# A change to a kernel

A Trainium2 kernel in raw Bass. Each change is traced through the code before it is run; then its result is given, and at the end why.

## The inputs

From the reference program:

~~~python
kernel_name = 'mk_hybrid_d1_jaxref_r4_4eb8dd'
~~~

The reference program's inputs, by name, type and shape:

~~~text
L0_attn_a_x: float32 [4, 1024, 256]
L0_attn_a_Wq: float32 [256, 256]
L0_attn_a_Wk: float32 [256, 256]
L0_attn_a_Wv: float32 [256, 256]
L0_attn_a_Wo: float32 [256, 256]
L0_attn_b_w_qkv: float32 [768, 256]
L0_attn_b_w_fc: float32 [256, 256]
L0_attn_b_b_fc: float32 [256]
L0_attn_b_gamma: float32 [256]
L0_attn_b_beta: float32 [256]
L0_ffn_norm_scale: float32 [256]
L0_ffn_gate_w: float32 [256, 8]
L0_ffn_gate_b: float32 [8]
L0_ffn_mlp1_w: float32 [8, 256, 1024]
L0_ffn_mlp1_b: float32 [8, 1024]
L0_ffn_mlp2_w: float32 [8, 512, 256]
L0_ffn_mlp2_b: float32 [8, 256]
~~~

## The kernel

This version passes the check below. Parts that the changes do not touch are left out, as marked.

~~~python
from contextlib import ExitStack
import concourse.bass as bass
from concourse import mybir
F32 = mybir.dt.float32
BF16 = mybir.dt.bfloat16
I32 = mybir.dt.int32
ALU = mybir.AluOpType
ACT = mybir.ActivationFunctionType
AX = mybir.AxisListType
P = 128
B, S, D = 4, 1024, 256
T = B * S
NT = T // P
# ... lines 14 to 16 left out
HG = 4
# ... lines 18 to 20 left out
ROUND = 1.5 * 2 ** 23
NEG = -1e30
# ... lines 23 to 28 left out
E, I = 8, 512
KI = I // P
LIMIT, ALPHA = 7.0, 1.702
MT = 2 * T // P + E - 1
SLOTS = MT * P
def paired(eng, count, body, lead=1):
# ... lines 35 to 59 left out
class Mem:
    def __init__(self, nc, ctx, tag="", spent=None, whole=None):
        self.nc, self.ctx, self.tag, self.spent, self.whole = nc, ctx, tag, spent, whole
    def sb(self, name, shape, dt=F32):
        return self.ctx.enter_context(self.nc.sbuf_tensor(self.tag + name, shape, dt))
    def ps(self, name, shape, dt=F32):
        return self.ctx.enter_context(self.nc.psum_tensor(self.tag + name, shape, dt))
    def sem(self, name):
        s = self.ctx.enter_context(self.nc.semaphore(self.tag + name))
        if self.spent is not None:
            assert s.num not in [t.num for t in self.spent], "a spent semaphore is used again"
            self.spent.append(s)
        return s
    def pool_dma_sem(self, name):
        return self.whole.enter_context(self.nc.semaphore(self.tag + name))
# ... lines 75 to 82 left out
def project_qkv(nc, mem, g, x_dram, qk_dram):
# ... lines 84 to 107 left out
    with nc.Block() as block:
        @block.sync
        def _(sp):
# ... lines 111 to 114 left out
            def step(c, s, first, last):
# ... lines 116 to 142 left out
        def _(pool):
            pads = g["V"][:, :, :, :, :].rearrange("p u k h c -> p (u k h) c")
            pool.memset(pads[:, :, DK:PAD], 0.0).then_inc(pad_done, 1)
            pool.wait_ge(pad_done, 1)
            pool.memset(pads[:, :, DK:DK + 1], 1.0)
            def step(c, s, first, last):
                for m in range(4):
                    slot = m % 2
                    pool.wait_ge(mid_done, 4 * c + m + 1)
                    pool.tensor_tensor(part[:, m, 2], rest[:, slot], part[:, m, 1],
                                       ALU.subtract).then_inc(lo_done, 1)
            paired(pool, CH, step)
        @block.scalar
        def _(act):
# ... lines 157 to 160 left out
            def step(c, s, first, last):
                act.wait_ge(t_done, c + 1)
                act.copy(nT[:, s, 1, :], p_t[:, 1, :]).then_inc(nT1_done, 1)
                for m in range(4):
                    slot = m % 2
# ... lines 166 to 178 left out
        def _(dve):
            def statistics(c, s):
                for t in range(4):
                    last = dve.bn_stats(stats[:, t, :], tile_of(g["X"], c * 4 + t))
# ... lines 183 to 193 left out
                    last = dve.tensor_scalar(n[:, s, t, :], tile_of(g["X"], c * 4 + t), mv[:, s, t, 0:1],
                                             rstd[:, s, t:t + 1], ALU.subtract, ALU.mult)
# ... lines 196 to 202 left out
            def step(c, s, first, last):
# ... lines 204 to 210 left out
                for m in range(4):
                    slot = m % 2
# ... lines 213 to 231 left out
        def _(pe):
            pe.wait_ge(w_in, 48)
            def step(c, s, first, last):
# ... lines 235 to 261 left out
RING = 3
# ... lines 263 to 270 left out
def sn_items():
    items = []
    for pair in range(HG // 2):
        hs = (2 * pair, 2 * pair + 1)
        for qb in range(2):
            w = (qb + 1) * P
            items.append(([(h, qb, 0, w, j * w) for j, h in enumerate(hs)], hs, w, qb))
        for qb in range(2, QB):
# ... lines 279 to 281 left out
        for qb in range(4, QB):
# ... lines 283 to 291 left out
def attend_a(nc, mem, g, qk_dram, o_dram):
    items = sn_items()
    NI = len(items)
    AHEAD = 10
    steps = st_steps()
    NS = len(steps)
    assert NI % RING == 1 and NS % RING == 0
    ends = [max(i for i, st in enumerate(steps) if st[0] == kb) + 1 for kb in range(QB)]
    Kst, Qst, kq_in = g["Kst"], g["Qst"], g["kq_in"]
# ... lines 301 to 306 stand in the diff
    mT = mem.sb("mT", [MROWS * HG * QB, P], BF16)
    p_st = mem.ps("p_st", [P, RING, 512])
    p_sn = mem.ps("p_sn", [P, RING, 512])
# ... lines 310 to 316 stand in the diff
    o_copied = [mem.sem(f"o_c{c}") for c in range(2)]
    o_out = [mem.sem(f"o_out{c}") for c in range(2)]
# ... lines 319 to 323 left out
    with nc.Block() as block:
        @block.sync
        def _(sp):
            def load_v(u, s):
                sp.dma_start(Vst[:, s], g["V"][:, bass.ds(u, 1)].rearrange("p u k h c -> p (u k) (h c)")
                             ).then_inc(v_in, 16)
# ... lines 330 to 338 left out
            def step(u, s):
                if not (isinstance(u, int) and u >= U - 2):
# ... lines 341 to 349 left out
                    sp.wait_ge(v_in, 16 * (u + 2))
                    sp.nop(nofuse=True)
                    load_v(u + 2, (s + 2) % 3)
                if not (isinstance(u, int) and u == U - 1):
                    max_rows(u + 1, (s + 1) % 3)
# ... lines 355 to 360 stand in the diff
                for kb in range(QB):
                    pool.wait_ge(exp_done, NS * u + ends[kb])
                    diag = weights(kb, slice(0, HG), kb * P, (kb + 1) * P)
                    pool.nop(nofuse=True)
                    pool.affine_select(out=diag, in_=diag, compare_op=ALU.is_ge, fill=0.0, base=0,
                                       pattern=[[0, HG], [1, P]], channel_multiplier=-1).then_inc(mask_done, 1)
            paired(pool, U, step)
        @block.scalar
        def _(act):
# ... lines 370 to 378 left out
            def step(u, s):
                first = is_first(u)
                for i, (kb, h, n, a, b) in enumerate(steps):
                    act.wait_ge(st_done, NS * u + i + 1)
                    if not (first and kb < 2):
                        used = kb - 1 if kb < 6 else kb - 3
                        act.wait_ge(pv_done, QB * u + used)
                    act.activation(weights(kb, slice(h, h + n), a, b),
                                   p_st[:, i % RING, 0:n * (b - a)].rearrange("p (n w) -> p n w", n=n),
                                   ACT.Exp, scale=DK ** -0.5).then_inc(exp_done, 1)
# ... lines 389 to 402 left out
        def _(dve):
            def maxima_row(u, s):
# ... lines 405 to 415 stand in the diff
                dve.tensor_tensor(mx[:, :, 4:8], mx[:, :, 4:8], mx[:, :, 8:12], ALU.max).then_inc(mx_step, 1)
                dve.wait_ge(mx_step, 4 * u + 1)
                dve.tensor_scalar(mpart[:, 0], mx[:, :, 0:8], -1.0, None, ALU.mult).then_inc(mx_step, 1)
                dve.wait_ge(mx_step, 4 * u + 2)
                dve.scalar_tensor_tensor(out=mrest[:, :, :], in0=mx[:, :, 0:8], scalar=-1.0, in1=mpart[:, 0],
                                         op0=ALU.mult, op1=ALU.subtract).then_inc(mx_step, 1)
                dve.wait_ge(mx_step, 4 * u + 3)
# ... lines 423 to 428 stand in the diff
        def _(pe):
            def scores_by_query(u, s, k):
                segments, hs, w, place = items[k]
                if k == 0:
                    pe.wait_ge(kq_in, LOADS * (u + 1))
                if k >= RING or not is_first(u):
                    pe.wait_ge(sn_read, NI * u + k + 1 - RING)
                if k == MT_ITEM + RING and not is_first(u):
                    pe.wait_ge(mT_done, u)
                if k == MT_ITEM and not is_first(u):
# ... lines 439 to 445 stand in the diff
                        mm = pe.matmul(p_sn[:, (s + k) % RING, col + kw - P:col + kw], g["identb"][:, :], g["maskb"][:, :],
                                       start=False, stop=True, skip_group_check=True)
                mm.then_inc(sn_done, 1)
            def maxima_by_row(u, s):
                pe.wait_ge(mp_done, u + 1)
                pe.transpose(turned_maxima(s), mpart[:, :, :, :].rearrange("p r h q -> p (r h q)"),
                             g["identb"][:, :]).then_inc(mr_done, 1)
            def scores_by_key(u, s, i):
                kb, h0, n, a, b = steps[i]
                if not (is_first(u) and i < RING):
                    pe.wait_ge(exp_done, NS * u + i + 1 - RING)
# ... lines 457 to 479 left out
            work = []
# ... lines 481 to 491 left out
            def step(u, s):
# ... lines 493 to 495 left out
                count = NI if left >= 2 else NI - AHEAD if left == 1 else 0
# ... lines 497 to 518 left out
def project_out(nc, mem, g, o_dram):
# ... lines 520 to 531 left out
        mem.sem(s) for s in ("rows_d", "rec_d", "on_d", "onT_d", "t_d", "px_d", "x_d", "st_d"))
    with nc.Block() as block:
        @block.sync
        def _(sp):
            sp.dma_start(wo[:, :, :], g["WoT"].rearrange("(k p) n -> p k n", p=P)).then_inc(w_in, 16)
            def step(j, s, first, last):
                if not first:
                    sp.wait_ge(rows_done, j - 1)
                src = o_dram[bass.ds((j // QB) * HG, HG), :, bass.ds((j % QB) * P, P)]
                sp.dma_start(Ot[:, s], src.rearrange("u p t -> p u t")).then_inc(o_in[s], 16)
                if s == 1:
                    e, k = j // (NT // E), (j // 2) % 2
                    sp.dma_start(g["w1"][:, bass.ds(e, 1), bass.ds(k, 1), :].rearrange("p e k n -> p (e k n)"),
                                 g["mlp1"][bass.ds(e, 1), bass.ds(k * P, P), :].rearrange("e p n -> p (e n)")
                                 ).then_inc(g["w_in"], 16)
                    sp.dma_start(g["w2"][:, bass.ds(e, 1), bass.ds(2 * k, 2), :].rearrange("p e k n -> p (e k) n"),
                                 g["mlp2"][bass.ds(e, 1), bass.ds(2 * k * P, 2 * P), :]
                                 .rearrange("e (k p) n -> p (e k) n", p=P)).then_inc(g["w_in"], 16)
            paired(sp, NT, step)
        @block.tensor
        def _(pe):
# ... lines 553 to 564 left out
            def step(j, s, first, last):
# ... lines 566 to 581 left out
        def _(act):
            def step(j, s, first, last):
                act.wait_ge(t_done, j + 1)
                act.copy(OnT[:, s, :], p_t[:, s, 0:D]).then_inc(onT_done, 1)
            paired(act, NT, step)
        @block.vector
        def _(dve):
            def add(j, s):
                dve.wait_ge(px_done, j + 1)
                x = tile_of(g["X"], j)
                dve.tensor_tensor(x, p_x[:, s, 0:D], x, ALU.add).then_inc(x_done, 1)
            def step(j, s, first, last):
# ... lines 594 to 615 left out
def scale_rows(nc, mem, g, t_dram, acc):
# ... lines 617 to 626 left out
    c_in, chain, roots, n_done, t_done, added, tp_done, tT_done, l_done, x_out = (
        mem.sem(s) for s in ("c_in", "chain", "roots", "n_d", "t_d", "added", "tp_d", "tT_d", "l_d", "x_out"))
    t_out = [mem.sem(f"t_out{s}") for s in range(2)]
    with nc.Block() as block:
        @block.sync
# ... lines 632 to 638 stand in the diff
                             t[:, 4 * (c % 2):4 * (c % 2) + 4, :]).then_inc(t_out[c % 2], 16)
                sp.wait_ge(added, 4 * c + 4)
                sp.dma_start(acc[c * 4 * P:(c + 1) * 4 * P, :].rearrange("(t p) d -> p t d", p=P),
                             g["X"][:, 4 * c:4 * c + 4, :]).then_inc(x_out, 16)
            sp.dma_start(acc[T:T + P, :], g["X"][:, 0, :]).then_inc(x_out, 16)
            for s in range(2):
                sp.wait_ge(t_out[s], 16 * (NT // 8))
            sp.wait_ge(x_out, 16 * (NT // 4 + 1))
        @block.scalar
        def _(act):
            for r in range(2):
                act.wait_ge(chain, 1 if r == 0 else 4)
                act.activation(root[:, r, :], var1[:, :], ACT.Sqrt, bias=g["eps"][:, :]).then_inc(roots, 1)
            for j in range(NT):
                act.wait_ge(tp_done, j + 1)
                act.copy(tT[:, j % 2, :], p_t[:, j % 2, 0:D]).then_inc(tT_done, 1)
        @block.vector
        def _(dve):
            count = [0]
            def link(ins):
                count[0] += 1
                ins.then_inc(chain, 1)
                dve.wait_ge(chain, count[0])
            link(dve.tensor_copy(var1[:, :], g["mv"][:, :, 1]))
            dve.wait_ge(roots, 1)
            link(dve.reciprocal(inv[:, 0, :], root[:, 0, :]))
            link(dve.tensor_tensor(var1[:, :], var1[:, :], inv[:, 0, :], ALU.mult))
# ... lines 666 to 672 stand in the diff
                dve.tensor_scalar(n[:, j % 4, :], g["X"][:, j, :], g["mv"][:, j, 0:1],
                                  inv[:, 0, j:j + 1], ALU.subtract, ALU.mult).then_inc(n_done, 1)
            def scale(j):
# ... lines 676 to 679 left out
                dve.scalar_tensor_tensor(out=t[:, j % 8, :], in0=n[:, j % 4, :], scalar=inv[:, 1, j:j + 1],
                                         in1=srep[:, :], op0=ALU.mult, op1=ALU.mult).then_inc(t_done, 1)
            for j in range(0, NT, 2):
                normalise(j)
                normalise(j + 1)
                scale(j)
# ... lines 686 to 692 stand in the diff
                    mm = pe.matmul(p_l[:, bass.ds(E * j, E)], tT[:, s, k * P:(k + 1) * P], gw[:, k, :],
                                   start=(k == 0), stop=(k == KD - 1), skip_group_check=True)
                mm.then_inc(l_done, 1)
            for j in range(NT):
                s = j % 2
                pe.wait_ge(t_done, j + 1)
                if j >= 2:
                    pe.wait_ge(tT_done, j - 1)
                for k in range(KD):
                    mm = pe.transpose(p_t[:, s, k * P:(k + 1) * P],
                                      t[:, j % 8, k * P:(k + 1) * P], g["ident"][:, :])
                mm.then_inc(tp_done, 1)
                if j:
                    logits(j - 1, 1 - s)
            logits(NT - 1, 1)
        @block.gpsimd
        def _(pool):
            for j in range(NT):
                pool.wait_ge(t_done, j + 1)
                x = g["X"][:, j, :]
                pool.tensor_tensor(x, x, n[:, j % 4, :], ALU.add).then_inc(added, 1)
def rank(nc, mem, g, t_dram, w_dram):
# ... lines 715 to 761 stand in the diff
            act.activation(diff[:, 1, :], diff[:, 0, :], ACT.Exp).then_inc(exp_done, 1)
            act.wait_ge(wt_done, 1)
            act.copy(wT[:, :], p_w[0:Q, 0:P]).then_inc(wT_done, 1)
        @block.vector
        def _(dve):
            count = [0]
            def link(ins):
# ... lines 769 to 777 stand in the diff
                link(dve.tensor_reduce(top, L[:, :, :], AX.X, ALU.max))
# ... lines 779 to 886 stand in the diff
    sig = mem.sb("sig", [P, 2, I])
# ... lines 888 to 890 left out
    yb = mem.sb("yb", [P, 2, D])
# ... lines 892 to 898 stand in the diff
    p_l = mem.ps("p_l", [P, 2, I])
    p_t = mem.ps("p_t", [P, 512])
    p_h = mem.ps("p_h", [P, 512])
    p_y = mem.ps("p_y", [P, 2, 512])
    y_out = mem.pool_dma_sem("y_out")
    tp_done, tT_done, g_done, l_done, glu_done, sig_done, lin_done, prod_done, hid_done, hp_done, hT_done, py_done, yb_done, y_done = (
        mem.sem(s) for s in ("tp_d", "tT_d", "g_d", "l_d", "glu_d", "sig_d", "lin_d", "prod_d", "hid_d", "hp_d",
                             "hT_d", "py_d", "yb_d", "y_d"))
    with nc.Block() as block:
        @block.sync
# ... lines 909 to 923 stand in the diff
                    pool.wait_ge(y_out, 16 * j)
                pool.indirect_dma_start(out=acc, out_offset=bass.IndirectOffsetOnAxis(
                    ap=g["result"][:, j:j + 1], axis=0), in_=y[:, j % 2, :], in_offset=None, compute_op=ALU.add
                ).then_inc(y_out, 16)
            for j in range(MT + 4):
                if j < MT:
                    load(j)
                if j >= 4:
                    store(j - 4)
            pool.wait_ge(y_out, 16 * MT)
        @block.tensor
        def _(pe):
            pe.wait_ge(g["w_in"], 2 * 16 * NT // 2)
            def rows(j, s, first):
                pe.wait_ge(xs_in[s], 16 * (j - s) + 32)
# ... lines 939 to 972 left out
            def step(j, s, first, last):
# ... lines 974 to 988 left out
        def _(act):
# ... lines 990 to 997 left out
            def result(j, s, first):
# ... lines 999 to 1003 left out
            def step(j, s, first, last):
# ... lines 1005 to 1018 left out
        def _(dve):
            def result(j, s, e, first):
# ... lines 1021 to 1030 left out
            def step(j, s, first, last):
# ... lines 1032 to 1035 left out
                dve.tensor_tensor(glu[:, s, :], p_g[:, s, :], bias(0), ALU.add).then_inc(g_read, 1)
# ... lines 1037 to 1039 left out
                dve.tensor_tensor(lin[:, s, :], p_l[:, s, :], bias(1), ALU.add).then_inc(l_read, 1)
# ... lines 1041 to 1043 left out
                dve.scalar_tensor_tensor(out=lin[:, s, :], in0=lin[:, s, :], scalar=1.0, in1=glu[:, s, :],
                                         op0=ALU.add, op1=ALU.mult).then_inc(prod_done, 1)
# ... lines 1046 to 1049 left out
                dve.tensor_tensor(hid[:, s, :], lin[:, s, :], sig[:, s, :], ALU.mult).then_inc(hid_done, 1)
                if not (first and s == 0):
                    result(j - 1, 1 - s, even[0] if s == 1 else expert_of(j - 1), isinstance(j, int) and j < 3)
# ... lines 1053 to 1060 stand in the diff
    gam = mem.sb("gam", [P, D])
    bet = mem.sb("bet", [P, D])
# ... lines 1063 to 1080 left out
    w_in, c_in = (mem.sem(s) for s in ("w_in", "c_in"))
    x_in = [mem.sem(f"x_in{c}") for c in range(NT // 4)]
    ww_done, ww_read, w_done, wa_read, wd_read = (mem.sem(s) for s in ("ww_d", "ww_r", "w_d", "wa_r", "wd_r"))
    st_done, mv_done, root_done, inv_done, coef_done = (
        [mem.sem(f"{s}{i}") for i in range(3)] for s in ("st_d", "mv_d", "root_d", "inv_d", "coef_d"))
    n_done, nb_done, xb_done, hn_done, hg_done, x2_done, n2_done, xn_done, t_done = (
        mem.sem(s) for s in ("n_d", "nb_d", "xb_d", "hn_d", "hg_d", "x2_d", "n2_d", "xn_d", "t_d"))
    ns_done, pv_done, vs_done = (mem.sem(s) for s in ("ns_d", "pv_d", "vs_d"))
    s_done, m_done, e_done, rec_done, mul_done, h_done = (
        mem.sem(s) for s in ("s_d", "m_d", "e_d", "rec_d", "mul_d", "h_d"))
# ... lines 1091 to 1107 left out
    with nc.Block() as block:
        @block.sync
        def _(sp):
# ... lines 1111 to 1122 left out
            sp.dma_start(bias[:, :], g["b_fc"].partition_broadcast(P)).then_inc(c_in, 16)
            sp.dma_start(bet[:, :], g["beta"].partition_broadcast(P)).then_inc(c_in, 16)
            sp.dma_start(gam[:, :], g["gamma"].partition_broadcast(P)).then_inc(c_in, 16)
            sp.dma_start(srep[:, :], g["scale"].partition_broadcast(P)).then_inc(c_in, 16)
# ... lines 1127 to 1132 stand in the diff
                sp.dma_start(t_dram[rows, :].rearrange("(t p) d -> p t d", p=P),
                             g["R"][:, 16 + 4 * (c % 4):20 + 4 * (c % 4), :]).then_inc(t_out[c % 2], 16)
                sp.wait_ge(xn_done, 4 * c + 4)
                sp.dma_start(acc[rows, :].rearrange("(t p) d -> p t d", p=P),
                             g["X"][:, 4 * c:4 * c + 4, :]).then_inc(x_out, 16)
            sp.dma_start(acc[T:T + P, :], g["X"][:, 0, :]).then_inc(x_out, 16)
# ... lines 1139 to 1142 left out
        def _(pool):
            def add_bias(j):
                pool.wait_ge(w_done, IT * (j // QB) + 4)
                pool.tensor_tensor(n_of(j), n_of(j), bias[:, :], ALU.add).then_inc(nb_done, 1)
# ... lines 1147 to 1178 left out
        def _(act):
# ... lines 1180 to 1283 left out
        def _(dve):
# ... lines 1285 to 1296 left out
            def coefficients(i, b):
                at = slice(QB * b, QB * (b + 1))
# ... lines 1299 to 1449 left out
        def _(pe):
# ... lines 1451 to 1562 left out
            logits(NT - 2)
def constants(nc, mem, g):
# ... lines 1565 to 1585 stand in the diff
            for name in ("ident", "identb"):
                pool.affine_select(out=g[name][:, :], in_=g[name][:, :], compare_op=ALU.not_equal, fill=1.0, base=0,
# ... lines 1588 to 1604 stand in the diff
    o_dram = nc.dram_tensor("o_rows", [U, P, S], F32).ap()
    t_dram = nc.dram_tensor("t_rows", [T, D], F32).ap()
    w_dram = nc.dram_tensor("pick_weights", [2 * T, 1], F32).ap()
    x_dram = nc.dram_tensor("x_rows", [T + P, D], F32).ap()
    with ExitStack() as whole:
        keep = Mem(nc, whole)
        g["X"] = keep.sb("X", [P, NT, D])
        g["st6"] = keep.sb("st6", [P, NT, 6])
        g["mv"] = keep.sb("mv_all", [P, NT, 2])
        g["mv2"] = keep.sb("mv2_all", [P, NT, 2])
        g["token"] = keep.sb("token", [P, MT], I32)
# ... lines 1616 to 1623 stand in the diff
        spent = []
        def phase(f, tag, *args, **kw):
            with ExitStack() as own:
                f(nc, Mem(nc, own, tag, spent, whole), g, *args, **kw)
# ... lines 1628 to 1636 left out
        g["w1"] = keep.sb("w1", [P, E, KD, 2 * I])
        g["w2"] = keep.sb("w2", [P, E, KI, D])
        phase(project_out, "a3_", o_dram)
        g["xs_in"] = [keep.sem(f"xs_in1_{s}") for s in range(2)]
        with ExitStack() as span:
# ... lines 1642 to 1654 stand in the diff
    c = np.ascontiguousarray
    def by_dim(w):
# ... lines 1657 to 1680 left out
~~~

## The check

Each version is built for the chip and then run in the instruction-level simulator with its race detector on. The run must end, and the outputs must be finite and agree with the reference within bounds. A version can fail by a data race, a semaphore race, a deadlock, NaN or inf, wrong values, a read of memory that it has not written, or a refusal by the build. The simulator fills memory that was never written with NaN and refuses most reads of bytes that still belong to an earlier tile. The race detector takes semaphore waits and drains, with what follows from them, as order. Queue order serves between TensorE's matmuls and transposes, except in the row-tile case below; on another engine it does not order a compute instruction's write after an earlier compute instruction's read, whatever the distance. It also counts as data races, when nothing orders them, two engines on one PSUM bank and 32-partition quadrant, reads included; two matmuls from different row tiles of one tiling mode into one bank and quadrant; and two Pool instructions in which different Q7 cores both read or both write the same 16 partitions, the cores being counted from each operand's start partition. A wait on an engine's compute instruction covers its earlier compute instructions. Most reads of SBUF or PSUM bytes last written under another tensor's name are refused, padding included.

## Change 1, to the kernel above

~~~diff
--- before.py
+++ after.py
@@ -301,6 +301,8 @@
     Vst = mem.sb("Vst", [P, 3, QB, P])
     Pt = mem.sb("Pt", [P, 2, HG, S])
     OT = mem.sb("OT", [P, 2, 512])
+    masked = mem.sb("masked", [P, RING, 512], BF16)
+    causal = mem.sb("causal", [P, 512])
     mx = mem.sb("mx", [P, HG, 12])
     mrest = mem.sb("mrest", [P, HG, QB])
     mpart = mem.sb("mpart", [P, MROWS, HG, QB], BF16)
@@ -310,7 +312,7 @@
     p_o = mem.ps("p_o", [P, 2, 512])
     def turned_maxima(s):
         return p_sn[0:MROWS * HG * QB, (s + MT_ITEM) % RING, :].bitcast(BF16)[:, 4 * P:5 * P]
-    v_in, m_in, ones_done = (mem.sem(s) for s in ("v_in", "m_in", "ones_d"))
+    v_in, m_in, ones_done, zero_done, causal_done = (mem.sem(s) for s in ("v_in", "m_in", "ones_d", "zero_d", "causal_d"))
     sn_done, sn_read, mx_step, mp_done = (mem.sem(s) for s in ("sn_d", "sn_r", "mx_step", "mp_d"))
     mr_done, mT_done = (mem.sem(s) for s in ("mr_d", "mT_d"))
     st_done, exp_done, mask_done, pv_done = (mem.sem(s) for s in ("st_d", "exp_d", "mask_d", "pv_d"))
@@ -355,6 +357,11 @@
             rotating(sp, step)
         @block.gpsimd
         def _(pool):
+            pool.memset(causal[:, :], 0.0).then_inc(zero_done, 1)
+            pool.wait_ge(zero_done, 1)
+            pool.affine_select(out=causal[:, 3 * P:512], in_=causal[:, 3 * P:512], compare_op=ALU.is_ge, fill=NEG, base=0,
+                               pattern=[[-1, P]], channel_multiplier=1).then_inc(causal_done, 1)
+            pool.wait_ge(causal_done, 1)
             pool.memset(Kst[ROWS:P, :, :, :], 1.0).then_inc(ones_done, 1)
             pool.wait_ge(ones_done, 1)
             def step(u, s, first, last):
@@ -405,11 +412,18 @@
                 dve.wait_ge(mr_done, u + 1)
                 dve.tensor_copy(mT[:, :], turned_maxima(s)).then_inc(mT_done, 1)
             def maxima(u, s):
-                for k, (_, hs, w, place) in enumerate(items):
+                for k, (segments, hs, w, place) in enumerate(items):
                     dve.wait_ge(sn_done, NI * u + k + 1)
-                    dve.tensor_reduce(mx[:, hs[0]:hs[-1] + 1, place],
-                                      p_sn[:, (s + k) % RING, 0:w * len(hs)].rearrange("p (h w) -> p h w", w=w),
-                                      AX.X, ALU.max).then_inc(sn_read, 1)
+                    h, qb, k0, kw, col = segments[0]
+                    if kw > 2 * P and k0 + kw == (qb + 1) * P:
+                        dve.nop(nofuse=True)
+                        dve.tensor_tensor_reduce(masked[:, (s + k) % RING, 0:w], p_sn[:, (s + k) % RING, 0:w], causal[:, 512 - w:512],
+                                                 1.0, NEG, ALU.add, ALU.max, mx[:, h, place:place + 1]
+                                                 ).then_inc(sn_read, 1)
+                    else:
+                        dve.tensor_reduce(mx[:, hs[0]:hs[-1] + 1, place],
+                                          p_sn[:, (s + k) % RING, 0:w * len(hs)].rearrange("p (h w) -> p h w", w=w),
+                                          AX.X, ALU.max).then_inc(sn_read, 1)
                     if k == MT_ITEM and not is_first(u):
                         maxima_row(u - 1, s)
                 dve.wait_ge(sn_read, NI * (u + 1))
@@ -423,6 +437,7 @@
                 dve.tensor_copy(mpart[:, 1], mrest[:, :, :]).then_inc(mx_step, 1)
                 dve.wait_ge(mx_step, 4 * u + 4)
                 dve.tensor_tensor(mpart[:, 2], mrest[:, :, :], mpart[:, 1], ALU.subtract).then_inc(mp_done, 1)
+            dve.wait_ge(causal_done, 1)
             rotating(dve, maxima)
             maxima_row(U - 1, U % 3)
         @block.tensor
@@ -439,7 +454,7 @@
                     maxima_by_row(u - 1, s)
                 for h, qb, k0, kw, col in segments:
                     out = p_sn[:, (s + k) % RING, col:col + kw]
-                    diagonal = k0 + kw == (qb + 1) * P
+                    diagonal = k0 + kw == (qb + 1) * P and kw <= 2 * P
                     mm = pe.matmul(out, Qst[0:ROWS, s, h, qb * P:(qb + 1) * P], Kst[0:ROWS, s, h, k0:k0 + kw],
                                    start=True, stop=True, skip_group_check=True)
                     if diagonal:
@@ -632,7 +647,6 @@
         def _(sp):
             sp.dma_start(srep[:, :], g["scale"].partition_broadcast(P)).then_inc(c_in, 16)
             sp.dma_start(gw[:, :, :], g["gate_w"].rearrange("(k p) e -> p k e", p=P)).then_inc(c_in, 16)
-            sp.dma_start(g["gb"][:, :], g["gate_b"].partition_broadcast(P)).then_inc(c_in, 16)
             for c in range(NT // 4):
                 sp.wait_ge(t_done, 4 * c + 4)
                 sp.dma_start(t_dram[c * 4 * P:(c + 1) * 4 * P, :].rearrange("(t p) d -> p t d", p=P),
@@ -666,7 +680,7 @@
             link(dve.tensor_tensor(var1[:, :], var1[:, :], inv[:, 0, :], ALU.mult))
             dve.wait_ge(roots, 2)
             link(dve.reciprocal(inv[:, 1, :], root[:, 1, :]))
-            dve.wait_ge(c_in, 48)
+            dve.wait_ge(c_in, 32)
             def normalise(j):
                 if j >= 4:
                     dve.wait_ge(added, j - 3)
@@ -686,7 +700,7 @@
                 scale(j + 1)
         @block.tensor
         def _(pe):
-            pe.wait_ge(c_in, 48)
+            pe.wait_ge(c_in, 32)
             def logits(j, s):
                 pe.wait_ge(tT_done, j + 1)
                 for k in range(KD):
@@ -715,47 +729,49 @@
     Q = 2 * NT
     QQ = 8
     b1 = g["R"][:, :, :].rearrange("p t d -> p (t d)").rearrange("p (e n) -> p e n", e=E)
+    gb = mem.sb("gb", [P, E])
     L = mem.sb("L", [P, NT, E])
     work = mem.sb("work", [P, NT, E])
-    oh = mem.sb("oh", [P, 2, NT, E])
-    chosen = mem.sb("chosen", [P, 2, NT, E])
+    oh = [mem.sb(f"oh{r}", [P, NT, E]) for r in range(2)]
     best = mem.sb("best", [P, 4, NT])
     picks = mem.sb("picks", [P, E, NT], BF16)
-    so_far = mem.sb("so_far", [P, E, NT], BF16)
+    tot = mem.sb("tot", [P, E, NT])
     cum = mem.sb("cum", [P, E, NT])
-    upto = mem.sb("upto", [P, E + 1])
-    cnt = mem.sb("cnt", [P, 5, E])
+    cnt = mem.sb("cnt", [P, 6, E])
     tiles = mem.sb("tiles", [P, MT, E])
     fslot = mem.sb("fslot", [P, MT])
     slot = mem.sb("slot", [P, Q])
-    slot_tile = mem.sb("slot_tile", [P, Q])
-    slot_row = mem.sb("slot_row", [P, Q])
-    in_row = mem.sb("in_row", [P, 2, QQ, P], BF16)
-    marked = mem.sb("marked", [P, 2, QQ, MT], BF16)
+    whole_tile = mem.sb("whole_tile", [P, Q])
+    slot_tile = mem.sb("slot_tile", [P, Q], BF16)
+    slot_row = mem.sb("slot_row", [P, Q], BF16)
+    in_row = mem.sb("in_row", [P, 2, P, QQ], BF16)
+    in_tile = mem.sb("in_tile", [P, 2, MT, QQ], BF16)
+    marked = mem.sb("marked", [P, 2, 2, MT, QQ], BF16)
     used = mem.sb("used", [P, MT])
-    row = mem.sb("row", [P, 2, MT])
+    row = mem.sb("row", [P, 3, MT])
+    code = mem.sb("code", [P, MT], I32)
     wT = mem.sb("wT", [Q, P])
     diff = mem.sb("diff", [P, 3, NT])
     w = mem.sb("w", [P, 2, NT])
     p_l = g["p_l"]
     p_w = mem.ps("p_w", [P, 512])
-    p_c = mem.ps("p_c", [P, 512])
-    p_e = mem.ps("p_e", [P, 512])
-    p_inv = mem.ps("p_inv", [P, 512])
-    chain, = (mem.sem(s) for s in ("chain",))
-    diff_done, exp_done, picks_done, far_done, counts_done = (
-        mem.sem(s) for s in ("diff_d", "exp_d", "picks_d", "far_d", "cnt_d"))
-    b_in, row_done, mark_done, inv_done, token_done, pick_done = (
-        mem.sem(s) for s in ("b_in", "row_d", "mark_d", "inv_d", "token_d", "pick_d"))
+    p_c = mem.ps("p_c", [P, 2, 512])
+    p_inv = mem.ps("p_inv", [P, 2, MT])
+    c_in, chain = (mem.sem(s) for s in ("c_in", "chain"))
+    diff_done, exp_done, picks_done, counts_done = (mem.sem(s) for s in ("diff_d", "exp_d", "picks_d", "cnt_d"))
+    b_in, tile_done, row_done, inv_done, token_done = (
+        mem.sem(s) for s in ("b_in", "tile_d", "row_d", "inv_d", "token_d"))
     w_done, wt_done, wT_done, w_out = (mem.sem(s) for s in ("w_d", "wt_d", "wT_d", "w_out"))
     with nc.Block() as block:
         @block.sync
         def _(sp):
+            sp.dma_start(gb[:, :], g["gate_b"].partition_broadcast(P)).then_inc(c_in, 16)
             for e in range(E):
                 sp.dma_start(b1[:, e, :], g["mlp1_b"][e, :].partition_broadcast(P)).then_inc(b_in, 16)
             sp.wait_ge(wT_done, 1)
             sp.dma_start(w_dram.rearrange("(q p) o -> q (p o)", p=P), wT[:, :]).then_inc(w_out, 16)
             sp.wait_ge(b_in, 16 * E)
+            sp.wait_ge(w_out, 16)
         @block.scalar
         def _(act):
             act.wait_ge(diff_done, 1)
@@ -769,9 +785,9 @@
                 count[0] += 1
                 ins.then_inc(chain, 1)
                 dve.wait_ge(chain, count[0])
-            dve.memset(upto[:, 0:1], 0.0)
+            dve.wait_ge(c_in, 16)
             link(dve.tensor_tensor(L[:, :, :], p_l[:, 0:NT * E].rearrange("p (i e) -> p i e", e=E),
-                                   g["gb"][:, :].unsqueeze(1).to_broadcast([P, NT, E]), ALU.add))
+                                   gb[:, :].unsqueeze(1).to_broadcast([P, NT, E]), ALU.add))
             rev = g["rev"][:, :].unsqueeze(1).to_broadcast([P, NT, E])
             for r in range(2):
                 top, place = best[:, r, :], best[:, 2 + r, :]
@@ -779,108 +795,102 @@
                 link(dve.tensor_tensor(work[:, :, :], L[:, :, :], top.unsqueeze(2).to_broadcast([P, NT, E]), ALU.is_ge))
                 link(dve.tensor_tensor(work[:, :, :], work[:, :, :], rev, ALU.mult))
                 link(dve.tensor_reduce(place, work[:, :, :], AX.X, ALU.max))
-                link(dve.tensor_tensor(oh[:, r], rev, place.unsqueeze(2).to_broadcast([P, NT, E]), ALU.is_equal))
+                link(dve.tensor_tensor(oh[r][:, :, :], rev, place.unsqueeze(2).to_broadcast([P, NT, E]), ALU.is_equal))
                 if r == 0:
-                    link(dve.scalar_tensor_tensor(out=L[:, :, :], in0=oh[:, 0], scalar=NEG, in1=L[:, :, :],
+                    link(dve.scalar_tensor_tensor(out=L[:, :, :], in0=oh[0][:, :, :], scalar=NEG, in1=L[:, :, :],
                                                   op0=ALU.mult, op1=ALU.add))
-            dve.tensor_tensor(picks[:, :, :], oh[:, 0].rearrange("p i e -> p e i"),
-                              oh[:, 1].rearrange("p i e -> p e i"), ALU.add).then_inc(picks_done, 1)
             dve.tensor_tensor(diff[:, 0, :], best[:, 1, :], best[:, 0, :], ALU.subtract).then_inc(diff_done, 1)
-            dve.wait_ge(picks_done, 1)
-            dve.tensor_tensor_scan(so_far[:, :, :].rearrange("p e i -> p (e i)"), g["ones"][:, 0:E * NT],
-                                   picks[:, :, :].rearrange("p e i -> p (e i)"), 0.0, ALU.mult, ALU.add
-                                   ).then_inc(far_done, 1)
+            dve.tensor_tensor(picks[:, :, :], oh[0][:, :, :].rearrange("p i e -> p e i"),
+                              oh[1][:, :, :].rearrange("p i e -> p e i"), ALU.add).then_inc(picks_done, 1)
             dve.wait_ge(exp_done, 1)
             link(dve.tensor_scalar(diff[:, 2, :], diff[:, 1, :], 1.0, None, ALU.add))
             link(dve.reciprocal(w[:, 0, :], diff[:, 2, :]))
             dve.tensor_tensor(w[:, 1, :], w[:, 0, :], diff[:, 1, :], ALU.mult).then_inc(w_done, 1)
             dve.wait_ge(counts_done, 1)
-            link(dve.tensor_copy(upto[:, 1:E + 1], p_e[:, 0:E]))
-            link(dve.tensor_tensor(cnt[:, 0, :], upto[:, 1:E + 1], upto[:, 0:E], ALU.subtract))
-            link(dve.tensor_scalar(cnt[:, 0, :], cnt[:, 0, :], 1.0 / P, 0.5 - 0.5 / P, ALU.mult, ALU.add))
-            link(dve.tensor_scalar(cnt[:, 0, :], cnt[:, 0, :], ROUND, None, ALU.add))
-            link(dve.tensor_scalar(cnt[:, 1, :], cnt[:, 0, :], ROUND, None, ALU.subtract))
+            link(dve.tensor_copy(tot[:, :, :], p_c[:, 1, 0:E * NT].rearrange("p (e i) -> p e i", e=E)))
+            flat = tot[:, :, :].rearrange("p e i -> p (e i)")
+            link(dve.tensor_tensor_scan(cum[:, :, :].rearrange("p e i -> p (e i)"), g["ones"][:, 0:E * NT], flat,
+                                        0.0, ALU.mult, ALU.add))
+            link(dve.tensor_tensor(cum[:, :, :], cum[:, :, :], tot[:, :, :], ALU.subtract))
+            link(dve.tensor_reduce(cnt[:, 0, :], tot[:, :, :], AX.X, ALU.add))
+            cmp = work[:, :, :].rearrange("p i e -> p (i e)").rearrange("p (e i) -> p e i", e=E)
+            link(dve.tensor_tensor(cmp, cnt[:, 0, :].unsqueeze(2).to_broadcast([P, E, NT]),
+                                   g["tile_starts"][:, 0:NT].unsqueeze(1).to_broadcast([P, E, NT]), ALU.is_gt))
+            link(dve.tensor_reduce(cnt[:, 1, :], cmp, AX.X, ALU.add))
             link(dve.tensor_tensor_scan(cnt[:, 2, :], g["ones"][:, 0:E], cnt[:, 1, :], 0.0, ALU.mult, ALU.add))
             link(dve.tensor_tensor(cnt[:, 3, :], cnt[:, 2, :], cnt[:, 1, :], ALU.subtract))
-            link(dve.scalar_tensor_tensor(out=cnt[:, 4, :], in0=cnt[:, 3, :], scalar=float(P), in1=upto[:, 0:E],
+            link(dve.scalar_tensor_tensor(out=cnt[:, 4, :], in0=cnt[:, 3, :], scalar=float(P), in1=cum[:, :, 0],
                                           op0=ALU.mult, op1=ALU.subtract))
-            link(dve.tensor_tensor(cum[:, :, :], p_c[:, 0:E * NT].rearrange("p (e i) -> p e i", e=E),
-                                   cnt[:, 4, :].unsqueeze(2).to_broadcast([P, E, NT]), ALU.add))
+            link(dve.tensor_tensor(cum[:, :, :], cum[:, :, :], cnt[:, 4, :].unsqueeze(2).to_broadcast([P, E, NT]), ALU.add))
+            link(dve.tensor_tensor(cum[:, :, :], p_c[:, 0, 0:E * NT].rearrange("p (e i) -> p e i", e=E), cum[:, :, :], ALU.add))
             for r in range(2):
-                dve.tensor_tensor(chosen[:, r], oh[:, r], cum[:, :, :].rearrange("p e i -> p i e"), ALU.mult
-                                  ).then_inc(chain, 1)
-            count[0] += 2
-            dve.wait_ge(chain, count[0])
-            link(dve.tensor_reduce(slot[:, :], chosen[:, :, :, :].rearrange("p r i e -> p (r i) e"), AX.X, ALU.add))
-            link(dve.tensor_scalar(slot_tile[:, :], slot[:, :], 1.0 / P, 0.5 / P - 0.5, ALU.mult, ALU.add))
-            link(dve.tensor_scalar(slot_tile[:, :], slot_tile[:, :], ROUND, None, ALU.add))
-            link(dve.tensor_scalar(slot_tile[:, :], slot_tile[:, :], ROUND, None, ALU.subtract))
-            link(dve.scalar_tensor_tensor(out=slot_row[:, :], in0=slot_tile[:, :], scalar=-float(P), in1=slot[:, :],
+                link(dve.tensor_tensor(work[:, :, :], oh[r][:, :, :], cum[:, :, :].rearrange("p e i -> p i e"), ALU.mult))
+                link(dve.tensor_reduce(slot[:, r * NT:(r + 1) * NT], work[:, :, :], AX.X, ALU.add))
+            link(dve.tensor_scalar(whole_tile[:, :], slot[:, :], 1.0 / P, 0.5 / P - 0.5, ALU.mult, ALU.add))
+            link(dve.tensor_scalar(whole_tile[:, :], whole_tile[:, :], ROUND, None, ALU.add))
+            link(dve.tensor_scalar(whole_tile[:, :], whole_tile[:, :], ROUND, None, ALU.subtract))
+            link(dve.tensor_copy(slot_tile[:, :], whole_tile[:, :]))
+            link(dve.scalar_tensor_tensor(out=slot_row[:, :], in0=whole_tile[:, :], scalar=-float(P), in1=slot[:, :],
                                           op0=ALU.mult, op1=ALU.add))
+            def mark(k):
+                at, s = slice(QQ * k, QQ * (k + 1)), k % 2
+                dve.wait_ge(tile_done, 3 * k + 1)
+                dve.tensor_tensor(marked[:, s, 0], in_tile[:, s],
+                                  g["place"][:, at].unsqueeze(1).to_broadcast([P, MT, QQ]), ALU.mult
+                                  ).then_inc(tile_done, 1)
+                dve.tensor_scalar(marked[:, s, 1], in_tile[:, s], g["row"][:, 0:1], None, ALU.mult
+                                  ).then_inc(tile_done, 1)
             for k in range(Q // QQ):
-                s = k % 2
+                at, s = slice(QQ * k, QQ * (k + 1)), k % 2
                 if k >= 2:
                     dve.wait_ge(inv_done, k - 1)
-                for i in range(QQ):
-                    q = QQ * k + i
-                    dve.tensor_scalar(in_row[:, s, i, :], g["ramp"][:, :], slot_row[:, q:q + 1], None, ALU.is_equal
-                                      ).then_inc(row_done, 1)
-                    dve.tensor_scalar(marked[:, s, i, :], g["ramp"][:, 0:MT], slot_tile[:, q:q + 1],
-                                      g["marks"][:, q:q + 1], ALU.is_equal, ALU.mult).then_inc(mark_done, 1)
+                dve.tensor_tensor(in_tile[:, s], slot_tile[:, at].unsqueeze(1).to_broadcast([P, MT, QQ]),
+                                  g["ramp_tile"][:, :, :], ALU.is_equal).then_inc(tile_done, 1)
+                dve.tensor_tensor(in_row[:, s], slot_row[:, at].unsqueeze(1).to_broadcast([P, P, QQ]),
+                                  g["ramp_row"][:, :, :], ALU.is_equal).then_inc(row_done, 1)
+                mark(k)
             link(dve.tensor_tensor(tiles[:, :, :], g["ramp"][:, 0:MT].unsqueeze(2).to_broadcast([P, MT, E]),
                                    cnt[:, 2, :].unsqueeze(1).to_broadcast([P, MT, E]), ALU.is_ge))
             link(dve.tensor_reduce(fslot[:, :], tiles[:, :, :], AX.X, ALU.add))
             link(dve.tensor_scalar(g["expert"][:, :], fslot[:, :], float(E - 1), None, ALU.min))
             dve.wait_ge(inv_done, Q // QQ)
-            coded = p_inv[:, 0:MT].bitcast(I32)
-            dve.tensor_scalar(g["token"][:, :], coded, 16, T - 1, ALU.logical_shift_right, ALU.bitwise_and
-                              ).then_inc(token_done, 1)
-            dve.tensor_scalar(g["pick"][:, :], coded, 16, 2 * T - 1, ALU.logical_shift_right, ALU.bitwise_and
-                              ).then_inc(pick_done, 1)
-            link(dve.tensor_scalar(used[:, :], p_inv[:, 0:MT], 0.5, None, ALU.is_ge))
-            dve.wait_ge(token_done, 1)
-            link(dve.tensor_tensor(row[:, 0, :], g["token"][:, :], g["spare"][:, :], ALU.subtract))
-            link(dve.tensor_tensor(row[:, 1, :], row[:, 0, :], used[:, :], ALU.mult))
-            link(dve.tensor_tensor(g["result"][:, :], row[:, 1, :], g["spare"][:, :], ALU.add))
+            link(dve.tensor_scalar(row[:, 0, :], p_inv[:, 0, :], float(P), -float(P), ALU.mult, ALU.add))
+            link(dve.tensor_tensor(code[:, :], p_inv[:, 1, :], row[:, 0, :], ALU.add))
+            dve.tensor_scalar(g["token"][:, :], code[:, :], T - 1, None, ALU.bitwise_and).then_inc(token_done, 1)
+            dve.tensor_scalar(used[:, :], p_inv[:, 0, :], 0.5, None, ALU.is_ge).then_inc(token_done, 1)
+            dve.wait_ge(token_done, 2)
+            dve.tensor_scalar(g["pick"][:, :], code[:, :], 2 * T - 1, None, ALU.bitwise_and)
+            link(dve.tensor_tensor(row[:, 1, :], g["token"][:, :], g["spare"][:, :], ALU.subtract))
+            link(dve.tensor_tensor(row[:, 2, :], row[:, 1, :], used[:, :], ALU.mult))
+            link(dve.tensor_tensor(g["result"][:, :], row[:, 2, :], g["spare"][:, :], ALU.add))
         @block.tensor
         def _(pe):
             pe.wait_ge(picks_done, 1)
-            pe.matmul(p_c[:, 0:E * NT], g["beforem"][:, :], picks[:, :, :].rearrange("p e i -> p (e i)"),
-                      start=True, stop=False)
-            pe.wait_ge(far_done, 1)
-            pe.matmul(p_e[:, 0:E], g["onesb"][:, :], so_far[:, :, NT - 1], start=True, stop=True)
-            pe.matmul(p_c[:, 0:E * NT], g["onesb"][:, :], so_far[:, :, :].rearrange("p e i -> p (e i)"),
-                      start=False, stop=True).then_inc(counts_done, 1)
+            flat = picks[:, :, :].rearrange("p e i -> p (e i)")
+            pe.matmul(p_c[:, 0, 0:E * NT], g["before"][:, :], flat, start=True, stop=True)
+            pe.matmul(p_c[:, 1, 0:E * NT], g["onesb"][:, :], flat, start=True, stop=True).then_inc(counts_done, 1)
             pe.wait_ge(w_done, 1)
             pe.transpose(p_w[0:Q, 0:P], w[:, :, :].rearrange("p r i -> p (r i)"), g["ident"][:, :]
                          ).then_inc(wt_done, 1)
             for q in range(Q):
-                k, i, s = q // QQ, q % QQ, q // QQ % 2
-                pe.wait_ge(row_done, q + 1)
-                pe.wait_ge(mark_done, q + 1)
-                mm = pe.matmul(p_inv[:, 0:MT], in_row[:, s, i, :], marked[:, s, i, :], start=(q == 0), stop=(q == Q - 1))
-                if i == QQ - 1:
+                k, s = q // QQ, q // QQ % 2
+                if q % QQ == 0:
+                    pe.wait_ge(row_done, k + 1)
+                    pe.wait_ge(tile_done, 3 * (k + 1))
+                mm = pe.matmul(p_inv[:, :, :].rearrange("p c m -> p (c m)"), in_row[:, s, :, q % QQ],
+                               marked[:, s, :, :, q % QQ].rearrange("p c m -> p (c m)"), start=(q == 0), stop=(q == Q - 1))
+                if q % QQ == QQ - 1:
                     mm.then_inc(inv_done, 1)
         @block.gpsimd
         def _(pool):
             pool.wait_ge(token_done, 1)
-            gather_rows(pool, g, t_dram, 0)
-            pool.wait_ge(pick_done, 1)
-            pool.wait_ge(w_out, 16)
-            gather_weight(pool, g, w_dram, 0)
-            gather_rows(pool, g, t_dram, 1)
-            gather_weight(pool, g, w_dram, 1)
+            for j in range(2):
+                gather_rows(pool, g, t_dram, j)
 def gather_rows(pool, g, t_dram, j):
     pool.indirect_dma_start(out=g["xs"][:, j % 2, :], out_offset=None, in_=t_dram,
                             in_offset=bass.IndirectOffsetOnAxis(ap=g["token"][:, j:j + 1], axis=0)
                             ).then_inc(g["xs_in"][j % 2], 16)
-def gather_weight(pool, g, w_dram, j):
-    pool.indirect_dma_start(out=g["wt"][:, j:j + 1], out_offset=None, in_=w_dram,
-                            in_offset=bass.IndirectOffsetOnAxis(ap=g["pick"][:, j:j + 1], axis=0)
-                            ).then_inc(g["xs_in"][j % 2], 16)
-def experts(nc, mem, g, t_dram, w_dram, acc, spent):
-    ended = list(spent)
-    del spent[:]
+def experts(nc, mem, g, t_dram, w_dram, acc):
     xs, xs_in = g["xs"], g["xs_in"]
     tT = mem.sb("tT", [P, 2, D])
     glu = mem.sb("glu", [P, 2, I])
@@ -892,7 +902,7 @@
     y = mem.sb("y", [P, 2, D])
     b2 = mem.sb("b2", [P, E, D])
     b2_in = mem.sem("b2_in")
-    wt = g["wt"]
+    wt = mem.sb("wt", [P, MT])
     b1 = g["R"][:, :, :].rearrange("p t d -> p (t d)").rearrange("p (e n) -> p e n", e=E)
     g_read, l_read = (mem.sem(s) for s in ("g_read", "l_read"))
     p_g = mem.ps("p_g", [P, 2, I])
@@ -909,15 +919,16 @@
         def _(sp):
             for e in range(E):
                 sp.dma_start(b2[:, e, :], g["mlp2_b"][e, :].partition_broadcast(P)).then_inc(b2_in, 16)
-            for s in ended:
-                sp.sem_clear(s)
         @block.gpsimd
         def _(pool):
             def load(j):
                 if j >= 2:
                     pool.wait_ge(tp_done, j - 1)
+                if j >= 2:
                     gather_rows(pool, g, t_dram, j)
-                    gather_weight(pool, g, w_dram, j)
+                pool.indirect_dma_start(out=wt[:, j:j + 1], out_offset=None, in_=w_dram,
+                                        in_offset=bass.IndirectOffsetOnAxis(ap=g["pick"][:, j:j + 1], axis=0)
+                                        ).then_inc(xs_in[j % 2], 16)
             def store(j):
                 pool.wait_ge(y_done, j + 1)
                 if j:
@@ -1053,8 +1064,10 @@
                 even[0] = e
             in_turn(dve, step, 2)
             result(MT - 1, 0, even[0], False)
-def layer_b(nc, mem, g, acc_in, t_dram, acc):
+def layer_b(nc, mem, g, spent, acc_in, t_dram, acc):
     SCALE = D ** -0.5
+    before = list(spent)
+    del spent[:]
     Mw = mem.sb("Mw", [P, KD, D])
     Nw = mem.sb("Nw", [P, KD, D])
     bias = mem.sb("bias", [P, D])
@@ -1127,6 +1140,8 @@
             sp.dma_start(gw[:, :, :], g["gate_w"].rearrange("(k p) e -> p k e", p=P)).then_inc(c_in, 16)
             for c in range(4, NT // 4):
                 load(c)
+            for s in before:
+                sp.sem_clear(s)
             for c in range(NT // 4):
                 rows = slice(4 * c * P, 4 * (c + 1) * P)
                 sp.wait_ge(t_done, 4 * c + 4)
@@ -1565,21 +1580,24 @@
     g["ident"] = mem.sb("ident", [P, P])
     g["identb"] = mem.sb("identb", [P, P], BF16)
     g["maskb"] = mem.sb("maskb", [P, P], BF16)
-    g["beforem"] = mem.sb("beforem", [P, P], BF16)
+    g["before"] = mem.sb("before", [P, P], BF16)
     g["onesb"] = mem.sb("onesb", [P, P], BF16)
     g["ones"] = mem.sb("ones", [P, E * NT])
     g["eps"] = mem.sb("eps", [P, 1])
     g["eps2"] = mem.sb("eps2", [P, 1])
     g["rev"] = mem.sb("rev", [P, E])
-    g["ramp"] = mem.sb("ramp", [P, P], BF16)
-    g["code"] = mem.sb("code", [P, 2 * NT], I32)
-    g["marks"] = mem.sb("marks", [P, 2 * NT])
+    g["tile_starts"] = mem.sb("tile_starts", [P, NT])
+    g["ramp"] = mem.sb("ramp", [P, P])
+    g["place"] = mem.sb("place", [P, 2 * NT], BF16)
+    g["ramp_tile"] = mem.sb("ramp_tile", [P, MT, 8], BF16)
+    g["ramp_row"] = mem.sb("ramp_row", [P, P, 8], BF16)
+    g["row"] = mem.sb("row", [P, 1])
     g["spare"] = mem.sb("spare", [P, MT])
-    set_done, code_done = (mem.sem(s) for s in ("set_d", "code_d"))
+    set_done, = (mem.sem(s) for s in ("set_d",))
     with nc.Block() as block:
         @block.gpsimd
         def _(pool):
-            for name, value in (("ident", 0.0), ("identb", 0.0), ("maskb", 0.0), ("beforem", -1.0), ("onesb", 1.0),
+            for name, value in (("ident", 0.0), ("identb", 0.0), ("maskb", 0.0), ("before", 1.0), ("onesb", 1.0),
                                 ("ones", 1.0), ("eps", EPS), ("eps2", EPS * EPS)):
                 pool.memset(g[name][:, :], value).then_inc(set_done, 1)
             pool.wait_ge(set_done, 8)
@@ -1588,17 +1606,16 @@
                                    pattern=[[-1, P]], channel_multiplier=1)
             pool.affine_select(out=g["maskb"][:, :], in_=g["maskb"][:, :], compare_op=ALU.is_ge, fill=NEG, base=0,
                                pattern=[[-1, P]], channel_multiplier=1)
-            pool.affine_select(out=g["beforem"][:, :], in_=g["beforem"][:, :], compare_op=ALU.is_ge, fill=0.0, base=0,
-                               pattern=[[-1, P]], channel_multiplier=1)
-            for name, base, by_row, step, count in (("rev", E, 0, -1, E), ("ramp", 0, 0, 1, P), ("spare", T, 1, 0, MT)):
+            pool.affine_select(out=g["before"][:, :], in_=g["before"][:, :], compare_op=ALU.is_gt, fill=0.0, base=0,
+                               pattern=[[1, P]], channel_multiplier=-1)
+            for name, base, by_row, step, count in (("rev", E, 0, -1, E), ("tile_starts", 0, 0, P, NT),
+                                                    ("ramp", 0, 0, 1, P), ("place", 1, 0, 1, 2 * NT),
+                                                    ("row", 0, 1, 1, 1), ("spare", T, 1, 0, MT)):
                 pool.iota(g[name][:, :], pattern=[[step, count]], base=base, channel_multiplier=by_row,
                           allow_small_or_imprecise_dtypes=True)
-            pool.iota(g["code"][:, :], pattern=[[P, 2 * NT]], base=2 * P * 2 * NT, channel_multiplier=1
-                      ).then_inc(code_done, 1)
-        @block.vector
-        def _(dve):
-            dve.wait_ge(code_done, 1)
-            dve.tensor_scalar(g["marks"][:, :].bitcast(I32), g["code"][:, :], 16, None, ALU.logical_shift_left)
+            for name, count in (("ramp_tile", MT), ("ramp_row", P)):
+                pool.iota(g[name][:, :, :], pattern=[[1, count], [0, 8]], base=0, channel_multiplier=0,
+                          allow_small_or_imprecise_dtypes=True)
 def program(nc, a, out):
     g = dict(a)
     qk_dram = nc.dram_tensor("qk_parts", [2, U, 3 * DK, HG, S], BF16).ap()
@@ -1616,8 +1633,6 @@
         g["result"] = keep.sb("result", [P, MT], I32)
         g["pick"] = keep.sb("pick", [P, MT], I32)
         g["expert"] = keep.sb("expert", [P, MT], I32)
-        g["wt"] = keep.sb("wt", [P, MT])
-        g["gb"] = keep.sb("gb", [P, E])
         g["w_in"] = keep.sem("w_in")
         g["kq_in"] = keep.sem("kq_in")
         constants(nc, keep, g)
@@ -1642,13 +1657,13 @@
             g["p_l"] = Mem(nc, span).ps("p_logits1", [P, 512])
             phase(scale_rows, "s1_", t_dram, x_dram)
             phase(rank, "r1_", t_dram, w_dram)
-        phase(experts, "e1_", t_dram, w_dram, x_dram, spent)
+        phase(experts, "e1_", t_dram, w_dram, x_dram)
         g["xs_in"] = [keep.sem(f"xs_in2_{s}") for s in range(2)]
         with ExitStack() as span:
             g["p_l"] = Mem(nc, span).ps("p_logits2", [P, 512])
-            phase(layer_b, "b_", x_dram, t_dram, out)
+            phase(layer_b, "b_", spent, x_dram, t_dram, out)
             phase(rank, "r2_", t_dram, w_dram)
-        phase(experts, "e2_", t_dram, w_dram, out, [])
+        phase(experts, "e2_", t_dram, w_dram, out)
 def laid_out(inputs):
     import numpy as np
     v = {k.split("_", 1)[1]: np.asarray(a) for k, a in inputs.items()}
~~~

### Trace

1. Hunks, in diff order.
   - attend_a gains `masked` (3 KiB), `causal` (2 KiB) and two semaphores. Pool builds the triangle, DVE takes wide diagonal items with `tensor_tensor_reduce`, and PE masks only `kw <= 2 * P`.
   - scale_rows loses the `gate_b` load, and its waits go from 48 to 32.
   - rank gets its own `gb`, and new count, slot and inversion arithmetic with semaphores `c_in` and `tile_done`. `p_c` becomes two banks and `p_inv` becomes `[P, 2, MT]`. Weight gathers leave.
   - experts owns `wt`, gathers every weight, and no longer clears semaphores.
   - layer_b receives `spent` and clears it.
   - constants swaps `beforem`, `code` and `marks` for `before`, `tile_starts`, `place`, `ramp_tile`, `ramp_row` and `row`.

2. The `causal` contents. The memset increments `zero_done`, Pool waits 1, and the select keeps 0 where p - i >= 0 and otherwise writes NEG in columns 384..511. Slicing `causal[:, 512 - w:512]` right-aligns the triangle for w = 384 or 512. DVE's `dve.wait_ge(causal_done, 1)` stands before `rotating`, so the first read follows both writes.

3. Does the new branch agree with PE? DVE tests `kw > 2 * P and k0 + kw == (qb + 1) * P`; PE masks when the same equality holds and `kw <= 2 * P`. The two are complementary for a one-segment item. Two segments of 384 or more do not fit 512 columns, and hs share one w, so such an item has one head. `sn_items` is partly left out, but the uniform `w * len(hs)` layout agrees with this.

4. Is `masked` a write-after-write race on DVE? Its slot is (s+k)%3. Item k on DVE waits `sn_done` NI*u+k+1; PE's item k waited `sn_read` NI*u+k-2, which the DVE instruction of item k-3 increments. Hence item k-3 completes before item k starts. Across u, NI%3==1 makes the slot advance with s, so the same chain holds. `mx` readers of the previous u end before its `mx_step` waits 4u+2 and 4u+3. Only one operand is in PSUM, and the accumulator `mx` is fp32, so the legality rules hold. The bf16 elementwise output is never read.

5. scale_rows: two DMAs give `c_in` 32, and both waits ask 32. The new `gb` load is the only increment of rank's `c_in`, DVE waits 16 before reading it, and no other engine reads it.

6. rank counts. `before[p,i]` is 1 where i - p > 0, so the first matmul gives an exclusive count over partitions; the ones matmul gives per-tile totals. PE waits `picks_done`; `counts_done` on the second matmul covers the first, and the two outputs lie in separate banks. The scan minus `tot` is an exclusive prefix over (e, i). `cnt[0] > 0, 128, ..., 3968` summed is the ceiling of count/128, at most 32. Slot = 128*tile start - expert's prefix + prefix + rank. Each step goes through `link`, the reuse of `work` as `cmp` included.

7. Rounding. slot/128 - 0.496 rounds to the floor: 127 gives 0.496, so 0; 128 gives 0.504, so 1. `slot_tile` up to 70 and `slot_row` up to 127 are exact in bf16.

8. The marking loop, k = 0, 1, 4, 7. `tile_done` rises three per k, all from DVE in order. `mark(0)` waits 1, `mark(1)` waits 4, `mark(7)` waits 22, each just the `in_tile` write. PE waits `row_done` k+1 and `tile_done` 3(k+1): 3, 6, ..., 24. Can `in_tile[s]` be overwritten while the marks of k-2 still read it? At k >= 2, DVE waits `inv_done` k-1, whose matmul group waited `tile_done` 3(k-1), so the marks of k-2 are done. At k = 4 that is `inv_done` 3, from group 2, after count 9. `in_row` and `marked` are covered by the same wait.

9. Operands of the inversion. The moving side is 142 columns at step 8 (c step 568 = 71*8, so the flattening is regular); the output is 568 bytes in one bank. Only q = 0 starts the group and all 64 accumulate there; the other groups use other banks. `place` is q+1 <= 64 and `row` <= 127, exact in bf16.

10. Decoding. code = p + 128*(q+1) - 128 = 128q + p, matching the `w_dram` layout. An empty slot gives -128; & 4095 gives 3968 and & 8191 gives 8064, both in range, and `used` = 0 sends the result to 4096+p. Pool's `token_done >= 1` can only be met by the token write, as the same engine increments it again later. `pick` has no increment of its own, yet the following linked instruction covers it and its readers are in the next phase.

11. Waits lost with the removed gathers. Pool's `w_out` wait vanished, but SP now has `sp.wait_ge(w_out, 16)` before rank ends. In experts, `xs_in` receives rows 16 plus weight 16 per use of a slot, so `16 * (j - s) + 32` still matches. From j = 2 both gathers follow `tp_done`, and each `wt` column is written once before use.

12. Constants. Eight memsets match `set_done` 8, and `affine_select` follows. The iotas write every new table fully before any later phase. `ramp` in fp32 serves `tiles`. Nothing printed still names `marks`, `beforem` or `code_done`.

13. Semaphores. `before = list(spent)` is taken at layer_b's start, after e1 has ended, and `del spent[:]` drops the check only from there. Could layer_b hold a number it clears? The passing kernel's experts did the same with `ended`, while the assertion forced fresh numbers through a1 to r1; an allocator that handed freed numbers back at once would have tripped it. Printed names give roughly 100 phase semaphores by e1 and 48 plus an unseen few in layer_b, under 256. The allocator's exact range is not printed, so a remainder of doubt stays. Increments on cleared semaphores were finished in earlier blocks; `y_out` and `xs_in` are not in `spent`.

14. Space. Constants grow by about 3.1 KiB and attend_a by 5 KiB more; e1 carries X, R, w1 and w2 (160 KiB by the indices used) plus working tiles. Left-out allocations prevent an exact total. Roughly 205 KiB comes out against about 208, so this is a residual risk.

15. Weighing. No fault was reached. The riskiest new access is the `in_tile` and `marked` reuse, closed by `dve.wait_ge(inv_done, k - 1)` together with PE's `tile_done` wait. The unseen limits are semaphore numbering and SBUF. The forecast is a pass.

Verdict before the run: it passes the check (chance of passing: 77 in 100).

### Result

The version failed with a semaphore race.

~~~text
SemaphoreRace: Activation (I-9929) increments semaphore 127:b_tT_d from 0 to 1 but is not ordered after SP (I-9370), which cleared it: on hardware the increment may land before that and be discarded.
~~~

## Trying a fix

The message says that Activation's increment of semaphore 127, layer_b's `b_tT_d`, is not ordered after SP's clear of that number. layer_b takes `before = list(spent)`, which holds the semaphores of every phase through e1. `del spent[:]` then empties the list that the assertion in `Mem.sem` reads, so layer_b's own allocations may take freed numbers, and 127 is evidently one. The moved loop `for s in before:` clears them inside the block in which layer_b already counts on them, and nothing makes Activation wait for SP. The clears must finish before any layer_b engine uses a reused number. Moving them earlier in SP's stream orders no engine that does not then wait, directly or through another engine, for something that SP issues after them. A block of their own, ahead of layer_b's main block, covers every reused number. No other `sem_clear` is printed.

~~~diff
--- before.py
+++ after.py
@@ -1069,4 +1069,9 @@
     before = list(spent)
     del spent[:]
+    with nc.Block() as block:
+        @block.sync
+        def _(sp):
+            for s in before:
+                sp.sem_clear(s)
     Mw = mem.sb("Mw", [P, KD, D])
     Nw = mem.sb("Nw", [P, KD, D])
@@ -1141,6 +1146,4 @@
             for c in range(4, NT // 4):
                 load(c)
-            for s in before:
-                sp.sem_clear(s)
             for c in range(NT // 4):
                 rows = slice(4 * c * P, 4 * (c + 1) * P)
~~~

The boundary between blocks orders the clears before every layer_b increment and wait, as it did between the passing kernel's experts and layer_b. No named semaphore or SBUF tile is added, and the e1 semaphores are cleared after their block has ended. Two risks remain: an e1 DMA count whose wait is left out, likely that of `b2_in`, and a wrong value later in r2 or e2 that this race hid. Both look small, so a pass is expected. Chance of passing: 85 in 100.

The patched version passed the check.

The run confirms that clears in a block of their own, ahead of layer_b's main block, remove the race and that no second fault shows in the check; the patched version was not run on a chip. The patch cures the fault and keeps the clears in layer_b. It gives up overlapping them with that phase's work. `experts`, before layer_b, is another place. The forecast's likely `b2_in` wait guesses at left-out lines.

## Why change 1 failed

A clear is safe only when ordered before the first increment and the first wait of the new use. Before the change the clears ran in `experts`, a block before layer_b's, so any of those numbers that layer_b reused had already been cleared.

A chip could be harmed: the engines run independently and synchronise only through semaphores, as the Trainium skill's architecture page says, so a late clear can erase a count and leave a waiter short, and a wait that comes before the clear can pass on the old count. Whether the timing brings that about rests partly on left-out lines. Not run.

The trace in hindsight. Step 13 went wrong. It asked the right question, "Could layer_b hold a number it clears?", and closed it with "The passing kernel's experts did the same with `ended`". That assumed a clear is as safe in one phase as in another. In the passing kernel the assertion kept the phases up to r1 distinct, and those from e1 on distinct among themselves, but never layer_b from the phases up to r1. The step's estimate of roughly 100 plus 48 "under 256" left out the kept semaphores and, as the step itself granted, did not know the allocator's range; a total under 256 does not show which numbers are handed out.

The printed code showed the danger: `sp.sem_clear(s)` carries no increment on which another engine could wait, and it stood in the same block as layer_b's own increments. Without the allocator's rule the collision was not certain, but nothing printed excluded it.

Step 13's "Increments on cleared semaphores were finished in earlier blocks" was false too: it held for the old uses of the numbers, not for layer_b's own. Step 1 had recorded the move. The patched version keeps the move and places a block boundary between the clears and the new uses.

To carry over. When semaphore clears move to another phase, check whether that phase can be given any of the cleared numbers, and if so which wait or block boundary orders each clear before the first increment and the first wait of the new use; an emptied reuse guard proves nothing.
